# Scratch output of the ScalarE reductions (junk) and the waits around peak_w and sum_row

A Trainium2 kernel in raw Bass, reviewed for correctness before it was run.

## The reference

~~~python
import numpy as np
import jax
import jax.numpy as jnp
def _softmax(x, axis=-1):
    return jax.nn.softmax(x, axis=axis)
def _gelu(x):
    return jax.nn.gelu(x, approximate=True)
def _silu(x):
    return jax.nn.silu(x)
def _sigmoid(x):
    return jax.nn.sigmoid(x)
def _layernorm(x, axis=-1, eps=1e-05):
    m = jnp.mean(x, axis=axis, keepdims=True)
    v = jnp.var(x, axis=axis, keepdims=True)
    return (x - m) / jnp.sqrt(v + eps)
def _scatter_add(tgt, idx, src, axis=0):
    return tgt.at[idx].add(src)
def _segment_sum(src, seg, n):
    return jax.ops.segment_sum(src, seg, n)
kernel_name = 'mk_xattn_ffn_d1_seqx_r4_3669d0'
def setup_inputs(seed: int=0):
    np.random.seed(seed)
    _w = jnp.asarray
    def _rec_inputs():
        import jax
        import jax.numpy as jnp
        _rk = jax.random.key(seed)
        x = -0.000125 + 0.9999 * jax.random.normal(jax.random.fold_in(_rk, 1), (2, 512, 1024), jnp.float32)
        _lenS = 512 - jax.random.randint(jax.random.fold_in(_rk, 7), (2,), 0, max(1, 512 // 4) + 1, jnp.int32)
        _lenS2 = 1024 - jax.random.randint(jax.random.fold_in(_rk, 8), (2,), 0, max(1, 1024 // 4) + 1, jnp.int32)
        _ctx_4096P = jax.random.normal(jax.random.fold_in(_rk, 11), (2, 16, 1024), jnp.float32)
        _ctx_4096c = jax.random.dirichlet(jax.random.fold_in(_rk, 511), 0.3 * jnp.ones((16,), jnp.float32), (2, 1024))
        _ctx_4096t = jnp.einsum('bsk,bkd->bsd', _ctx_4096c, _ctx_4096P)
        _ctx_4096t = _ctx_4096t * jax.lax.rsqrt(jnp.mean(jnp.square(_ctx_4096t)) + 1e-12) * 0.953939
        ctx_4096 = -5.72187e-05 + 0.999849 * (_ctx_4096t + 0.3 * jax.random.normal(jax.random.fold_in(_rk, 611), (2, 1024, 1024), jnp.float32))
        return (x, ctx_4096)
    x, ctx_4096 = _rec_inputs()
    def _L0_xattn_setup():
        import jax, jax.numpy as jnp
        import numpy as np
        QMIN = 0.0
        QMAX = 255.0
        def fake_quant(x, scale, zp):
            s = scale.reshape(())
            z = zp.reshape(())
            q = jnp.clip(jnp.round(x / s + z), QMIN, QMAX)
            return (q - z) * s
        key = jax.random.key(seed)
        k1, k2 = jax.random.split(key)
        B, M, K, N = (4, 512, 1024, 1024)
        x1 = jax.random.normal(k1, (B, M, K), dtype=jnp.float32)
        x2 = jax.random.normal(k2, (B, K, N), dtype=jnp.float32)
        x1_scale = jnp.full((1,), 8.0 / 255.0, dtype=jnp.float32)
        x1_zp = jnp.full((1,), 128.0, dtype=jnp.float32)
        x2_scale = jnp.full((1,), 8.0 / 255.0, dtype=jnp.float32)
        x2_zp = jnp.full((1,), 128.0, dtype=jnp.float32)
        return {'x1': x1, 'x2': x2, 'x1_scale': x1_scale, 'x1_zp': x1_zp, 'x2_scale': x2_scale, 'x2_zp': x2_zp}
    _L0_xattn_all = _L0_xattn_setup()
    _L0_xattn_in = {k: v for k, v in _L0_xattn_all.items() if k in ('x1_scale', 'x1_zp', 'x2_scale', 'x2_zp')}
    del _L0_xattn_all
    def _L0_ffn_setup():
        import jax, jax.numpy as jnp
        import numpy as np
        D_IN = 1024
        D_OUT = 1024
        RANK = 16
        NUM_EXPERTS = 8
        TOP_K = 2
        SCALING = 32.0 / RANK
        key = jax.random.key(seed)
        ks = jax.random.split(key, 6)
        x = jax.random.normal(ks[0], (4, 512, D_IN), dtype=jnp.float32)
        W_base = jax.random.normal(ks[1], (D_OUT, D_IN), dtype=jnp.float32) * (1.0 / np.sqrt(D_IN))
        b_base = jax.random.normal(ks[2], (D_OUT,), dtype=jnp.float32) * 0.01
        W_router = jax.random.normal(ks[3], (NUM_EXPERTS, D_IN), dtype=jnp.float32) * 0.01
        A_stack = jax.random.uniform(ks[4], (NUM_EXPERTS, RANK, D_IN), dtype=jnp.float32, minval=-1.0, maxval=1.0) * (1.0 / np.sqrt(D_IN))
        B_stack = jax.random.normal(ks[5], (NUM_EXPERTS, D_OUT, RANK), dtype=jnp.float32) * 0.02
        return {'x': x, 'W_base': W_base, 'b_base': b_base, 'W_router': W_router, 'A_stack': A_stack, 'B_stack': B_stack}
    _L0_ffn_all = _L0_ffn_setup()
    _L0_ffn_in = {k: v for k, v in _L0_ffn_all.items() if k in ('W_base', 'b_base', 'W_router', 'A_stack', 'B_stack')}
    del _L0_ffn_all
    return {'x': x, 'ctx_4096': ctx_4096, 'L0_xattn_x1_scale': _L0_xattn_in['x1_scale'], 'L0_xattn_x1_zp': _L0_xattn_in['x1_zp'], 'L0_xattn_x2_scale': _L0_xattn_in['x2_scale'], 'L0_xattn_x2_zp': _L0_xattn_in['x2_zp'], 'L0_ffn_W_base': _L0_ffn_in['W_base'], 'L0_ffn_b_base': _L0_ffn_in['b_base'], 'L0_ffn_W_router': _L0_ffn_in['W_router'], 'L0_ffn_A_stack': _L0_ffn_in['A_stack'], 'L0_ffn_B_stack': _L0_ffn_in['B_stack']}
def reference(x, ctx_4096, L0_xattn_x1_scale, L0_xattn_x1_zp, L0_xattn_x2_scale, L0_xattn_x2_zp, L0_ffn_W_base, L0_ffn_b_base, L0_ffn_W_router, L0_ffn_A_stack, L0_ffn_B_stack):
    import jax
    import jax.numpy as jnp
    def _L0_xattn_ref(x1, x2, x1_scale, x1_zp, x2_scale, x2_zp):
        import jax, jax.numpy as jnp
        import numpy as np
        QMIN = 0.0
        QMAX = 255.0
        def fake_quant(x, scale, zp):
            s = scale.reshape(())
            z = zp.reshape(())
            q = jnp.clip(jnp.round(x / s + z), QMIN, QMAX)
            return (q - z) * s
        q1 = fake_quant(x1, x1_scale, x1_zp)
        q2 = fake_quant(x2, x2_scale, x2_zp)
        return jnp.matmul(q1, q2)
    def _L0_ffn_ref(x, W_base, b_base, W_router, A_stack, B_stack):
        import jax, jax.numpy as jnp
        import numpy as np
        D_IN = 1024
        D_OUT = 1024
        RANK = 16
        NUM_EXPERTS = 8
        TOP_K = 2
        SCALING = 32.0 / RANK
        orig_shape = x.shape
        xf = x.reshape(-1, D_IN)
        logits = xf @ W_router.T
        probs = jax.nn.softmax(logits, axis=-1)
        topk_p, topk_i = jax.lax.top_k(probs, TOP_K)
        topk_p = topk_p / jnp.sum(topk_p, axis=-1, keepdims=True)
        combine = jnp.sum(jax.nn.one_hot(topk_i, NUM_EXPERTS, dtype=xf.dtype) * topk_p[..., None], axis=1)
        h = jnp.einsum('nd,erd->ner', xf, A_stack)
        h = h * combine[..., None]
        lora_out = jnp.einsum('ner,eor->no', h, B_stack) * SCALING
        base_out = xf @ W_base.T + b_base
        out = base_out + lora_out
        return out.reshape(orig_shape[:-1] + (D_OUT,))
    x = x + _L0_xattn_ref(_layernorm(x, axis=-1), ctx_4096, L0_xattn_x1_scale, L0_xattn_x1_zp, L0_xattn_x2_scale, L0_xattn_x2_zp)
    x = x + _L0_ffn_ref(_layernorm(x, axis=-1), L0_ffn_W_base, L0_ffn_b_base, L0_ffn_W_router, L0_ffn_A_stack, L0_ffn_B_stack)
    return x
_drawn_inputs = setup_inputs
def setup_inputs(seed=0):
    import zlib
    import numpy as np
    out = dict(_drawn_inputs(seed))
    spreads = {}
    factors = {'L0_ffn_b_base': 64.0,
     'L0_ffn_W_router': 8.0,
     'L0_ffn_A_stack': 8.0,
     'L0_ffn_B_stack': 8.0}
    for name, (base, spread) in spreads.items():
        noise = np.random.default_rng([zlib.crc32(name.encode()), seed]).standard_normal(out[name].shape)
        drawn = base * np.exp(spread * noise) if base else spread * noise
        out[name] = jnp.asarray(drawn.astype(out[name].dtype))
    for name, factor in factors.items():
        out[name] = (out[name] * factor).astype(out[name].dtype)
    return out
~~~

## The kernel before

This version failed with a data race:

~~~text
RaceCondition: Single-core race (core 0)
WRITE(junk) without proper synchronization with prior op WRITE(junk) which is Activation instruction #21, but this WRITE is only synchronized with Activation instructions through #13.
Prior Instruction I-209 : ACT Activation wait:S[stage_in0]>=48 out=[dt.bfloat16@junk_set:[[1024, 128], [1, 1024]], dt.float32@peak_set+2:[[10, 128], [1, 1]]] in=[dt.float32@stage_set:[[8192, 128], [1, 1024]], 0, 1, 0] func=ActivationFunctionType.Abs  update:S[w_peak_act]++1
Current Instruction I-211 : ACT Activation wait:S[stage_in1]>=48 out=[dt.bfloat16@junk_set:[[1024, 128], [1, 1024]], dt.float32@peak_set+3:[[10, 128], [1, 1]]] in=[dt.float32@stage_set+1024:[[8192, 128], [1, 1024]], 0, 1, 0] func=ActivationFunctionType.Abs  update:S[w_peak_act]++1
~~~

~~~python
from contextlib import ExitStack
import concourse.bass as bass
from concourse import mybir
P = 128
ALU = mybir.AluOpType
ACT = mybir.ActivationFunctionType
AX = mybir.AxisListType
F32 = mybir.dt.float32
F32R = mybir.dt.float32r
F16 = mybir.dt.float16
BF16 = mybir.dt.bfloat16
U8 = mybir.dt.uint8
I32 = mybir.dt.int32
U32 = mybir.dt.uint32
OFFSET = 1024.0
OFFSET_PAIR = 0x64006400
MIDDLE = 128.0
EPS = 1e-5
Y_SCALE = 1024.0
W_TOP = 16384.0
FLOOR = 1e-30
EXPONENT = 0x7F800000
RSQRT_SEED = float(0x5F3759DF)
SCALING = 2.0
def xattn_ffn(nc, x, ctx_kv, quant, w_t, bias, ar_t, b_t, out):
    B, S, D = x.shape
    T = B * S // P
    K = D // P
    ER = b_t.shape[0]
    EX = 8
    RANK = ER // EX
    AR = ar_t.shape[1] // K
    H = 512
    NH = D // H
    N = B * K
    WARM_UP = 24
    RING = 8
    TB = T // B
    assert ER == P and AR == ER + EX and NH == 2 and K == RING and T == 8 and B == 2
    x_tiles = x.rearrange("b (t p) d -> (b t) p d", p=P)
    out_tiles = out.rearrange("b (t p) d -> (b t) p d", p=P)
    ctx_tiles = ctx_kv.rearrange("b (k p) n -> (b k) p n", p=P)
    w_tiles = w_t.rearrange("(k p) n -> k p n", p=P)
    with ExitStack() as stack:
        def sb(name, shape, dt):
            return stack.enter_context(nc.sbuf_tensor(name, shape, dt))
        def sem(name):
            return stack.enter_context(nc.semaphore(name))
        xs = sb("xs", [P, T, D], F32)
        stage = sb("stage", [P, RING, D], F32)
        a2 = sb("a2", [P, N, D], F16)
        a1 = sb("a1", [P, T, D], F16)
        a1_t = sb("a1_t", [P, 4, K, P], F16)
        corr = sb("corr", [P, B, D], F32)
        bias_sb = sb("bias_sb", [P, D], F32)
        b_raw = sb("b_raw", [P, D], F32)
        w_hi = sb("w_hi", [P, K, D], F16)
        w_lo = sb("w_lo", [P, K, D], F16)
        ar_raw = sb("ar_raw", [P, K, AR], F32)
        ar_hi = sb("ar_hi", [P, K, AR], F16)
        ar_lo = sb("ar_lo", [P, K, AR], F16)
        b_hi = sb("b_hi", [P, D], F32R)
        b_lo = sb("b_lo", [P, D], F32R)
        y = sb("y", [P, D], F32)
        yt_hi = sb("yt_hi", [P, 2, K, P], F16)
        yt_lo = sb("yt_lo", [P, 2, K, P], F16)
        junk = sb("junk", [P, D], BF16)
        hc = sb("hc", [P, ER], F32)
        hct_hi = sb("hct_hi", [P, P], F32R)
        hct_lo = sb("hct_lo", [P, P], F32R)
        ident = sb("ident", [P, P], F32)
        ident16 = sb("ident16", [P, P], F16)
        ones16 = sb("ones16", [P, 3 * P], F16)
        ones_b = sb("ones_b", [P, P], BF16)
        diag = sb("diag", [P, 3, P], BF16)
        expert_i = sb("expert_i", [P, EX], I32)
        expert = sb("expert", [P, EX], F32)
        prm = sb("prm", [P, 4], F32)
        inv_s = sb("inv_s", [P, 4], F32)
        con = sb("con", [P, 16], F32)
        con_i = sb("con_i", [P, 1], I32)
        bn = sb("bn", [P, 2, 2, 6], F32)
        mv = sb("mv", [P, 2, 2], F32)
        rsq = sb("rsq", [P, 5, 2], F32)
        peak = sb("peak", [P, 2 + K], F32)
        top_w = sb("top_w", [P, 1], F32)
        power = sb("power", [P, 3], F32)
        scale = sb("scale", [P, 3], F32)
        ar_undo = sb("ar_undo", [P, 1], F32)
        q_scale = sb("q_scale", [P, T], F32)
        q_bias = sb("q_bias", [P, T], F32)
        rowsum = sb("rowsum", [P, T], F32)
        row_term = sb("row_term", [P, T], F32)
        y_scale = sb("y_scale", [P, 2], F32)
        y_bias = sb("y_bias", [P, 2], F32)
        top = sb("top", [P, 8], F32)
        top_i = sb("top_i", [P, 8], U32)
        top_f = sb("top_f", [P, 8], F32)
        gate = sb("gate", [P, 8], F32)
        c1 = sb("c1", [P, EX], F32)
        c2 = sb("c2", [P, EX], F32)
        cw = sb("cw", [P, EX], F32)
        ps = stack.enter_context(nc.psum_tensor("ps", [P, 8, H], F32))
        (s12, d1, z2c, col_scale, col_bias, row_scale, row_shift, centre_1, minus_centre, d1s, den_scale,
         w_undo, ratio) = (con[:, i:i + 1] for i in range(13))
        def s1_bank(t):
            return 4 * (t // 2 % 2) + 2 * (t % 2)
        def a1_bank(t):
            return 4 * (t // 2 % 2) + t % 2
        def yt_banks(t):
            return slice(2, 4) if t == 0 else slice(6, 8)
        def low_bytes(tile):
            return tile.bitcast(U8)[:, 0:2 * D:2]
        COLSUM_BANK = 6
        PEAK_BANK = 6
        PEAK_W_BANK = 0
        OUT_BANK = [0, 4]
        AR_BANK = 2
        HCT = slice(256, 256 + P)
        LAST_PIECES = ((0, H), (H, H + H // 2), (H + H // 2, D))
        MAX_ON_ACT = (0, 1, 2, 4, 6)
        MAX_ON_DVE = (3, 5, 7)
        quant_in = sem("quant_in")
        x_in = [sem(f"x_in{t}") for t in range(T)]
        stage_in = [sem(f"stage_in{r}") for r in range(RING)]
        ar_in, b_in, bias_in = sem("ar_in"), sem("b_in"), sem("bias_in")
        stored = sem("stored")
        ident_ready, iota_ready, ident16_ready, ones_ready = (sem(n) for n in ("ident_ready", "iota_ready",
                                                                              "ident16_ready", "ones_ready"))
        a1_filled, a1_rest_filled, a2_filled = sem("a1_filled"), sem("a1_rest_filled"), sem("a2_filled")
        consts_ready = sem("consts_ready")
        vec_step = sem("vec_step")
        x_quantised = sem("x_quantised")
        a1_transposed, a1t_ready = sem("a1_transposed"), sem("a1t_ready")
        ctx_ready = sem("ctx_ready")
        stage1_done, x1_summed = sem("stage1_done"), sem("x1_summed")
        colsum_done, corr_ready, x1_ready = sem("colsum_done"), sem("corr_ready"), sem("x1_ready")
        rows_summed = sem("rows_summed")
        ar_diag_ready, ar_peaks_done = sem("ar_diag_ready"), sem("ar_peaks_done")
        ar_scale_ready, ar_hi_ready, ar_lo_ready = sem("ar_scale_ready"), sem("ar_hi_ready"), sem("ar_lo_ready")
        w_peak_act = sem("w_peak_act")
        w_diag_ready, w_peaks_done, w_scale_ready = sem("w_diag_ready"), sem("w_peaks_done"), sem("w_scale_ready")
        w_hi_ready, w_lo_ready = sem("w_hi_ready"), sem("w_lo_ready")
        b_hi_ready, b_lo_ready = sem("b_hi_ready"), sem("b_lo_ready")
        y_scaled, y_ready, y_transposed = sem("y_scaled"), sem("y_ready"), sem("y_transposed")
        first_half_hi, first_half_lo = sem("first_half_hi"), sem("first_half_lo")
        yt_hi_ready, yt_lo_ready = sem("yt_hi_ready"), sem("yt_lo_ready")
        ar_done = sem("ar_done")
        gate_diff, gate_exp, hc_ready = sem("gate_diff"), sem("gate_exp"), sem("hc_ready")
        hc_transposed, hct_hi_ready, hct_lo_ready = sem("hc_transposed"), sem("hct_hi_ready"), sem("hct_lo_ready")
        out_done, bias_added, out_summed = sem("out_done"), sem("bias_added"), sem("out_summed")
        def staged(n):
            return stage_in[n % RING], 16 * (n // RING + 1)
        block = stack.enter_context(nc.Block())
        @block.sync
        def _(sp):
            def load_x(t):
                sp.dma_start(xs[:, t, :], x_tiles[t]).then_inc(x_in[t], 16)
            def load_staged(n):
                if n >= RING:
                    sp.wait_ge(ctx_ready, n - RING + 1)
                src = ctx_tiles[n] if n < N else w_tiles[n - N]
                sp.dma_start(stage[:, n % RING, :], src).then_inc(stage_in[n % RING], 16)
            load_x(0)
            load_x(1)
            for n in range(4):
                load_staged(n)
            load_x(2)
            load_x(3)
            load_staged(4)
            load_staged(5)
            load_x(4)
            load_x(5)
            load_staged(6)
            load_staged(7)
            load_staged(8)
            load_staged(9)
            load_x(6)
            load_x(7)
            for n in range(10, N):
                load_staged(n)
            sp.dma_start(ar_raw[:, :, :].rearrange("p k c -> p (k c)"), ar_t).then_inc(ar_in, 16)
            for n in range(N, N + K):
                load_staged(n)
            sp.dma_start(b_raw[:, :], b_t).then_inc(b_in, 16)
            sp.dma_start(bias_sb[:, :], bias.partition_broadcast(P)).then_inc(bias_in, 16)
            for t in range(T - 1):
                sp.wait_ge(out_summed, t + 1)
                sp.dma_start(out_tiles[t], xs[:, t, :]).then_inc(stored, 16)
            for i, (start, end) in enumerate(LAST_PIECES):
                sp.wait_ge(out_summed, T + i)
                sp.dma_start(out_tiles[T - 1][:, start:end], xs[:, T - 1, start:end]).then_inc(stored, 16)
            sp.wait_ge(stored, 16 * (T - 1 + len(LAST_PIECES)))
        @block.gpsimd
        def _(pool):
            def fill(tile):
                return nc.gpsimd.memset(tile.rearrange("p t d -> p (t d)").bitcast(U32), OFFSET_PAIR)
            def add_corr(t):
                pool.wait_ge(x1_summed, t + 1)
                pool.wait_ge(corr_ready, t // TB + 1)
                nc.gpsimd.tensor_tensor(xs[:, t, :], xs[:, t, :], corr[:, t // TB, :], ALU.add).then_inc(x1_ready, 1)
            nc.gpsimd.memset(ident[:, :], 0.0).then_inc(ident_ready, 1)
            pool.wait_ge(ident_ready, 1)
            nc.gpsimd.affine_select(out=ident[:, :], in_=ident[:, :], compare_op=ALU.not_equal, fill=1.0,
                                    base=0, pattern=[[-1, P]], channel_multiplier=1).then_inc(ident_ready, 1)
            for first, last in ((0, 2), (2, 4), (4, 8)):
                fill(a2[:, first:last, :]).then_inc(a2_filled, 1)
            nc.gpsimd.iota(expert_i[:, :], pattern=[[1, EX]], base=0, channel_multiplier=0).then_inc(iota_ready, 1)
            fill(a2[:, 8:16, :]).then_inc(a2_filled, 1)
            fill(a1[:, 4:8, :]).then_inc(a1_rest_filled, 1)
            for t in range(T):
                add_corr(t)
        @block.scalar
        def _(act):
            def quantise_ctx(n):
                if n in (0, 2, 4, 8):
                    act.wait_ge(a2_filled, {0: 1, 2: 2, 4: 3, 8: 4}[n])
                act.wait_ge(*staged(n))
                nc.scalar.activation(low_bytes(a2[:, n, :]), stage[:, n % RING, :], ACT.Identity,
                                     bias=prm[:, 3:4], scale=inv_s[:, 2:3]).then_inc(ctx_ready, 1)
            def make_corr(b):
                act.wait_ge(colsum_done, b + 1)
                nc.scalar.activation(corr[:, b, :].rearrange("p (h n) -> p h n", h=NH),
                                     ps[:, COLSUM_BANK:COLSUM_BANK + NH, :], ACT.Identity,
                                     bias=col_bias, scale=col_scale).then_inc(corr_ready, 1)
            def sum_row(t):
                act.wait_ge(x_quantised, t + 1)
                nc.scalar.activation(junk[:, :], a1[:, t, :], ACT.Copy, bias=-OFFSET - MIDDLE,
                                     accum_out=rowsum[:, t:t + 1]).then_inc(rows_summed, 1)
            def peak_w(k):
                act.wait_ge(*staged(N + k))
                nc.scalar.activation(junk[:, :], stage[:, k, :], ACT.Abs,
                                     accum_out=peak[:, 2 + k:3 + k]).then_inc(w_peak_act, 1)
            def split_ar():
                act.wait_ge(ar_scale_ready, 1)
                for cols, i in ((slice(0, ER), 0), (slice(ER, AR), 1)):
                    nc.scalar.activation(ar_hi[:, :, cols], ar_raw[:, :, cols], ACT.Identity,
                                         scale=scale[:, i:i + 1]).then_inc(ar_hi_ready, 1)
            def split_w(k):
                act.wait_ge(*staged(N + k))
                act.wait_ge(w_scale_ready, 1)
                nc.scalar.activation(w_hi[:, k, :], stage[:, k, :], ACT.Identity,
                                     scale=scale[:, 2:3]).then_inc(w_hi_ready, 1)
            def split_b():
                act.wait_ge(b_in, 16)
                nc.scalar.activation(b_hi[:, :], b_raw[:, :], ACT.Copy).then_inc(b_hi_ready, 1)
            def make_y(t):
                p = t % 2
                act.wait_ge(y_scaled, t + 1)
                if t > 0:
                    act.wait_ge(y_transposed, t)
                nc.scalar.activation(y[:, :], xs[:, t, :], ACT.Identity, bias=y_bias[:, p:p + 1],
                                     scale=y_scale[:, p:p + 1]).then_inc(y_ready, 1)
            def split_first_yt():
                act.wait_ge(y_transposed, 1)
                for h, ready in ((0, first_half_hi), (1, yt_hi_ready)):
                    nc.scalar.activation(yt_hi[:, 0, h * K // 2:(h + 1) * K // 2, :].rearrange("p k c -> p (k c)"),
                                         ps[:, 2 + h, :], ACT.Copy).then_inc(ready, 1)
            def split_yt(t):
                act.wait_ge(y_transposed, t + 1)
                nc.scalar.activation(yt_hi[:, t % 2, :, :].rearrange("p (h k) c -> p h (k c)", h=2),
                                     ps[:, yt_banks(t), :], ACT.Copy).then_inc(yt_hi_ready, 1)
            def gate_weight(t):
                act.wait_ge(gate_diff, t + 1)
                nc.scalar.activation(gate[:, 1:2], gate[:, 0:1], ACT.Exp, scale=ar_undo[:, 0:1]).then_inc(gate_exp, 1)
            def split_hct(t):
                act.wait_ge(hc_transposed, t + 1)
                nc.scalar.activation(hct_hi[:, :], ps[:, AR_BANK, HCT], ACT.Copy).then_inc(hct_hi_ready, 1)
            act.dma_start(prm[:, :], quant.partition_broadcast(P)).then_inc(quant_in, 16)
            act.wait_ge(ones_ready, 1)
            nc.scalar.activation(gate[:, 0:1], ones16[:, 0:1], ACT.Copy)
            act.wait_ge(quant_in, 16)
            act.wait_ge(consts_ready, 1)
            for n in range(9):
                quantise_ctx(n)
            make_corr(0)
            for n in range(9, N):
                quantise_ctx(n)
            make_y(0)
            peak_w(0)
            peak_w(1)
            split_ar()
            peak_w(2)
            make_corr(1)
            peak_w(4)
            peak_w(6)
            split_first_yt()
            split_w(0)
            split_w(1)
            split_w(2)
            make_y(1)
            split_w(3)
            split_w(4)
            split_w(5)
            gate_weight(0)
            split_w(6)
            split_w(7)
            split_b()
            split_yt(1)
            split_hct(0)
            sum_row(0)
            sum_row(1)
            for t in range(1, T):
                if t + 1 < T:
                    make_y(t + 1)
                gate_weight(t)
                if t + 1 < T:
                    sum_row(t + 1)
                split_hct(t)
                if t + 1 < T:
                    split_yt(t + 1)
        @block.vector
        def _(dve):
            steps = [0]
            def then(ins):
                steps[0] += 1
                ins.then_inc(vec_step, 1)
                dve.wait_ge(vec_step, steps[0])
            def statistics(t, p):
                nc.vector.bn_stats(bn[:, p, 0, :], xs[:, t, 0:H])
                return nc.vector.bn_stats(bn[:, p, 1, :], xs[:, t, H:D])
            def inverse_roots(slots):
                def each(step):
                    for p in slots:
                        last = step(p)
                    then(last)
                def at(i, p):
                    return rsq[:, i, p:p + 1]
                def var(p):
                    return mv[:, p, 1:2]
                each(lambda p: nc.vector.bn_aggr(mv[:, p, :], bn[:, p, :, :].rearrange("p a b -> p (a b)")))
                for p in slots:
                    nc.vector.tensor_scalar(at(0, p), var(p), EPS, 0.5, ALU.add, ALU.mult)
                each(lambda p: nc.vector.tensor_scalar(at(1, p), var(p), EPS, None, ALU.add))
                each(lambda p: nc.vector.tensor_scalar(at(2, p).bitcast(I32), at(1, p).bitcast(I32), -0.5, RSQRT_SEED,
                                                       ALU.mult, ALU.add))
                for i in range(3):
                    old, new = at(2 + i % 2, slots[0]), at(3 - i % 2, slots[0])
                    each(lambda p, i=i: nc.vector.tensor_scalar(at(4, p), at(2 + i % 2, p), at(2 + i % 2, p), at(0, p),
                                                                ALU.mult, ALU.mult))
                    each(lambda p, i=i: nc.vector.tensor_scalar(at(3 - i % 2, p), at(4, p), -1.5, at(2 + i % 2, p),
                                                                ALU.add, ALU.mult))
                return [at(3, p) for p in slots]
            def statistics_x(t):
                dve.wait_ge(x_in[t], 16)
                return statistics(t, t % 2)
            def scale_x(t):
                for p, minus_r in enumerate(inverse_roots([0, 1])):
                    nc.vector.tensor_scalar(q_scale[:, t + p:t + p + 1], minus_r, -1.0, inv_s[:, 0:1],
                                            ALU.mult, ALU.mult)
                    last = nc.vector.tensor_scalar(rsq[:, 0, p:p + 1], mv[:, p, 0:1], minus_r, inv_s[:, 0:1],
                                                   ALU.mult, ALU.mult)
                then(last)
                for p in range(2):
                    last = nc.vector.tensor_scalar(q_bias[:, t + p:t + p + 1], rsq[:, 0, p:p + 1], prm[:, 1:2], None,
                                                   ALU.add)
                then(last)
            def quantise_x(t):
                if t == 4:
                    dve.wait_ge(a1_rest_filled, 1)
                nc.vector.tensor_scalar(low_bytes(a1[:, t, :]), xs[:, t, :], q_scale[:, t:t + 1],
                                        q_bias[:, t:t + 1], ALU.mult, ALU.add).then_inc(x_quantised, 1)
            def prepare_pair(t):
                statistics_x(t)
                then(statistics_x(t + 1))
                scale_x(t)
                quantise_x(t)
                quantise_x(t + 1)
            def take_a1t(t):
                dve.wait_ge(a1_transposed, t + 1)
                if t >= 4:
                    dve.wait_ge(stage1_done, t - 3)
                nc.vector.tensor_scalar(a1_t[:, t % 4, :, :].rearrange("p k c -> p (k c)"),
                                        ps[:, a1_bank(t), :].bitcast(F16), minus_centre, None,
                                        ALU.add).then_inc(a1t_ready, 1)
            def sum_x1(t):
                dve.wait_ge(stage1_done, t + 1)
                dve.wait_ge(x_quantised, t + 1)
                nc.vector.scalar_tensor_tensor(
                    out=xs[:, t, :].rearrange("p (h n) -> p h n", h=NH),
                    in0=ps[:, s1_bank(t):s1_bank(t) + 2, :], scalar=s12,
                    in1=xs[:, t, :].rearrange("p (h n) -> p h n", h=NH),
                    op0=ALU.mult, op1=ALU.add).then_inc(x1_summed, 1)
            def scale_y(tiles):
                for t in tiles:
                    dve.wait_ge(x1_ready, t + 1)
                    if t >= 2:
                        dve.wait_ge(y_ready, t - 1)
                    last = statistics(t, t % 2)
                then(last)
                slots = [t % 2 for t in tiles]
                for p, minus_r in zip(slots, inverse_roots(slots)):
                    nc.vector.tensor_scalar(y_scale[:, p:p + 1], minus_r, -Y_SCALE, None, ALU.mult)
                    last = nc.vector.tensor_scalar(y_bias[:, p:p + 1], mv[:, p, 0:1], minus_r, Y_SCALE,
                                                   ALU.mult, ALU.mult)
                last.then_inc(y_scaled, len(tiles))
            def spread(peaks, i):
                return nc.vector.tensor_scalar(diag[:, i, :], ident16[:, :], peaks, None, ALU.mult)
            def to_powers(first, last):
                some = slice(first, last)
                then(nc.vector.tensor_scalar(power[:, some], power[:, some], FLOOR, None, ALU.max))
                then(nc.vector.tensor_scalar(power[:, some].bitcast(I32), power[:, some].bitcast(I32), EXPONENT, None,
                                             ALU.bitwise_and))
                then(nc.vector.reciprocal(scale[:, some], power[:, some]))
            def peaks_ar():
                dve.wait_ge(ar_in, 16)
                nc.vector.tensor_reduce(peak[:, 0:1], ar_raw[:, :, 0:ER], AX.XY, ALU.max, apply_absolute_value=True)
                then(nc.vector.tensor_reduce(peak[:, 1:2], ar_raw[:, :, ER:AR], AX.XY, ALU.max,
                                             apply_absolute_value=True))
                spread(peak[:, 0:1], 0)
                spread(peak[:, 1:2], 1).then_inc(ar_diag_ready, 1)
            def scale_ar():
                dve.wait_ge(ar_peaks_done, 1)
                then(nc.vector.tensor_reduce(power[:, 0:2], ps[:, PEAK_BANK, 0:2 * P].rearrange("p (g n) -> p g n", g=2),
                                             AX.X, ALU.max))
                to_powers(0, 2)
                nc.vector.tensor_scalar(ar_undo[:, :], power[:, 1:2], 1.0 / (W_TOP * Y_SCALE), None, ALU.mult)
                nc.vector.tensor_scalar(ratio, scale[:, 0:1], 1.0 / SCALING, None, ALU.mult)
                then(nc.vector.tensor_scalar(scale[:, 0:2], scale[:, 0:2], W_TOP, None, ALU.mult))
                nc.vector.memset(top[:, 0:1], 0.0).then_inc(ar_scale_ready, 1)
            def split_ar():
                dve.wait_ge(ar_hi_ready, 2)
                for cols, i in ((slice(0, ER), 0), (slice(ER, AR), 1)):
                    nc.vector.scalar_tensor_tensor(out=ar_lo[:, :, cols], in0=ar_raw[:, :, cols],
                                                   scalar=scale[:, i:i + 1], in1=ar_hi[:, :, cols],
                                                   op0=ALU.mult, op1=ALU.subtract).then_inc(ar_lo_ready, 1)
            def peak_w(k):
                dve.wait_ge(*staged(N + k))
                nc.vector.tensor_reduce(peak[:, 2 + k:3 + k], stage[:, k, :], AX.X, ALU.max, apply_absolute_value=True)
            def peaks_w():
                dve.wait_ge(w_peak_act, len(MAX_ON_ACT))
                then(nc.vector.tensor_reduce(top_w[:, :], peak[:, 2:2 + K], AX.X, ALU.max))
                spread(top_w[:, :], 2).then_inc(w_diag_ready, 1)
            def scale_w():
                dve.wait_ge(w_peaks_done, 1)
                then(nc.vector.tensor_reduce(power[:, 2:3], ps[:, PEAK_W_BANK, 0:P], AX.X, ALU.max))
                to_powers(2, 3)
                nc.vector.tensor_scalar(w_undo, power[:, 2:3], 1.0 / (W_TOP * Y_SCALE), None, ALU.mult)
                nc.vector.tensor_scalar(den_scale, power[:, 2:3], ratio, None, ALU.mult)
                then(nc.vector.tensor_scalar(scale[:, 2:3], scale[:, 2:3], W_TOP, None, ALU.mult))
                nc.vector.memset(top[:, 0:1], 0.0).then_inc(w_scale_ready, 1)
            def split_w(k):
                dve.wait_ge(w_hi_ready, k + 1)
                nc.vector.scalar_tensor_tensor(out=w_lo[:, k, :], in0=stage[:, k, :], scalar=scale[:, 2:3],
                                               in1=w_hi[:, k, :], op0=ALU.mult,
                                               op1=ALU.subtract).then_inc(w_lo_ready, 1)
            def split_b():
                dve.wait_ge(b_hi_ready, 1)
                nc.vector.tensor_tensor(b_lo[:, :], b_raw[:, :], b_hi[:, :].bitcast(F32),
                                        ALU.subtract).then_inc(b_lo_ready, 1)
            def split_first_yt():
                for h, hi_ready, lo_ready in ((0, first_half_hi, first_half_lo), (1, yt_hi_ready, yt_lo_ready)):
                    part = (slice(None), 0, slice(h * K // 2, (h + 1) * K // 2))
                    dve.wait_ge(hi_ready, 1)
                    nc.vector.tensor_tensor(yt_lo[part].rearrange("p k c -> p (k c)"), ps[:, 2 + h, :],
                                            yt_hi[part].rearrange("p k c -> p (k c)"),
                                            ALU.subtract).then_inc(lo_ready, 1)
            def split_yt(t):
                def halves(a):
                    return a.rearrange("p (h k) c -> p h (k c)", h=2)
                dve.wait_ge(yt_hi_ready, t + 1)
                nc.vector.tensor_tensor(halves(yt_lo[:, t % 2, :, :]), ps[:, yt_banks(t), :],
                                        halves(yt_hi[:, t % 2, :, :]), ALU.subtract).then_inc(yt_lo_ready, 1)
            def gate_tile(t):
                logits = ps[:, AR_BANK, ER:AR]
                dve.wait_ge(ar_done, t + 1)
                then(nc.vector.max(top[:, :], logits))
                nc.vector.tensor_scalar(gate[:, 0:1], top[:, 1:2], top[:, 0:1], None,
                                        ALU.subtract).then_inc(gate_diff, 1)
                then(nc.vector.max_index(top_i[:, :], top[:, :], logits))
                then(nc.vector.tensor_copy(top_f[:, :], top_i[:, :]))
                dve.wait_ge(gate_exp, t + 1)
                then(nc.vector.tensor_scalar(gate[:, 2:3], gate[:, 1:2], 1.0, den_scale, ALU.add, ALU.mult))
                then(nc.vector.reciprocal(gate[:, 3:4], gate[:, 2:3]))
                nc.vector.tensor_scalar(c1[:, :], expert[:, :], top_f[:, 0:1], gate[:, 3:4], ALU.is_equal, ALU.mult)
                then(nc.vector.tensor_scalar(gate[:, 4:5], gate[:, 1:2], gate[:, 3:4], None, ALU.mult))
                then(nc.vector.tensor_scalar(c2[:, :], expert[:, :], top_f[:, 1:2], gate[:, 4:5],
                                             ALU.is_equal, ALU.mult))
                then(nc.vector.tensor_tensor(cw[:, :], c1[:, :], c2[:, :], ALU.add))
                nc.vector.tensor_tensor(hc[:, :].rearrange("p (e r) -> p e r", e=EX),
                                        ps[:, AR_BANK, 0:ER].rearrange("p (e r) -> p e r", e=EX),
                                        cw[:, :].unsqueeze(2).to_broadcast([P, EX, RANK]),
                                        ALU.mult).then_inc(hc_ready, 1)
            def split_hct(t):
                dve.wait_ge(hct_hi_ready, t + 1)
                nc.vector.tensor_tensor(hct_lo[:, :], ps[:, AR_BANK, HCT], hct_hi[:, :].bitcast(F32),
                                        ALU.subtract).then_inc(hct_lo_ready, 1)
            def add_bias(t):
                dve.wait_ge(rows_summed, t + 1)
                then(nc.vector.tensor_scalar(row_term[:, t:t + 1], rowsum[:, t:t + 1], row_shift, row_scale,
                                             ALU.add, ALU.mult))
                dve.wait_ge(y_ready, t + 1)
                dve.wait_ge(bias_in, 16)
                nc.vector.scalar_tensor_tensor(out=xs[:, t, :], in0=xs[:, t, :], scalar=row_term[:, t:t + 1],
                                               in1=bias_sb[:, :], op0=ALU.add, op1=ALU.add).then_inc(bias_added, 1)
            def sum_out(t):
                dve.wait_ge(out_done, t + 1)
                dve.wait_ge(bias_added, t + 1)
                nc.vector.scalar_tensor_tensor(
                    out=xs[:, t, :].rearrange("p (h n) -> p h n", n=H),
                    in0=ps[:, OUT_BANK[t % 2]:OUT_BANK[t % 2] + NH, :], scalar=w_undo,
                    in1=xs[:, t, :].rearrange("p (h n) -> p h n", n=H),
                    op0=ALU.mult, op1=ALU.add).then_inc(out_summed, 1)
            nc.vector.memset(ones16[:, :], 1.0).then_inc(ones_ready, 1)
            nc.vector.memset(ones_b[:, :], 1.0).then_inc(ones_ready, 1)
            for first in (0, 2):
                nc.vector.memset(a1[:, first:first + 2, :].rearrange("p t d -> p (t d)").bitcast(U32),
                                 OFFSET_PAIR).then_inc(a1_filled, 1)
            dve.wait_ge(quant_in, 16)
            nc.vector.reciprocal(inv_s[:, 0:1], prm[:, 0:1])
            nc.vector.reciprocal(inv_s[:, 2:3], prm[:, 2:3]).then_inc(consts_ready, 1)
            nc.vector.tensor_scalar(s12, prm[:, 0:1], prm[:, 2:3], None, ALU.mult)
            nc.vector.tensor_scalar(z2c, prm[:, 3:4], OFFSET, None, ALU.add)
            then(nc.vector.tensor_scalar(centre_1, prm[:, 1:2], 0.0, 255.0, ALU.max, ALU.min))
            then(nc.vector.tensor_copy(con_i[:, :], centre_1))
            then(nc.vector.tensor_copy(centre_1, con_i[:, :]))
            nc.vector.tensor_scalar(minus_centre, centre_1, OFFSET, -1.0, ALU.add, ALU.mult)
            nc.vector.tensor_scalar(d1, centre_1, prm[:, 1:2], None, ALU.subtract)
            nc.vector.tensor_scalar(row_shift, centre_1, MIDDLE, -float(D), ALU.subtract, ALU.mult)
            then(nc.vector.tensor_scalar(row_scale, z2c, s12, -1.0, ALU.mult, ALU.mult))
            then(nc.vector.tensor_scalar(col_scale, d1, s12, None, ALU.mult))
            nc.vector.tensor_scalar(d1s, col_scale, z2c, -float(D), ALU.mult, ALU.mult)
            dve.wait_ge(a1_filled, 2)
            statistics_x(0)
            then(statistics_x(1))
            nc.vector.tensor_copy(col_bias, d1s).then_inc(consts_ready, 1)
            scale_x(0)
            quantise_x(0)
            quantise_x(1)
            dve.wait_ge(ident_ready, 2)
            nc.vector.tensor_copy(ident16[:, :], ident[:, :]).then_inc(ident16_ready, 1)
            take_a1t(0)
            take_a1t(1)
            prepare_pair(2)
            take_a1t(2)
            take_a1t(3)
            prepare_pair(4)
            sum_x1(0)
            sum_x1(1)
            take_a1t(4)
            take_a1t(5)
            prepare_pair(6)
            sum_x1(2)
            sum_x1(3)
            scale_y((0, 1))
            take_a1t(6)
            take_a1t(7)
            peaks_ar()
            scale_ar()
            peak_w(3)
            split_ar()
            sum_x1(4)
            sum_x1(5)
            peak_w(5)
            peak_w(7)
            peaks_w()
            scale_w()
            split_first_yt()
            split_w(0)
            split_w(1)
            split_w(2)
            sum_x1(6)
            sum_x1(7)
            split_w(3)
            split_w(4)
            dve.wait_ge(iota_ready, 1)
            then(nc.vector.tensor_copy(expert[:, :], expert_i[:, :]))
            gate_tile(0)
            split_w(5)
            split_w(6)
            split_w(7)
            split_b()
            split_yt(1)
            split_hct(0)
            add_bias(0)
            scale_y((2,))
            for t in range(1, T):
                gate_tile(t)
                sum_out(t - 1)
                split_hct(t)
                add_bias(t)
                if t + 2 < T:
                    scale_y((t + 2,))
                if t + 1 < T:
                    split_yt(t + 1)
            last = T - 1
            dve.wait_ge(bias_added, T)
            for start, end in LAST_PIECES:
                dve.wait_ge(out_done, T + start // H)
                nc.vector.scalar_tensor_tensor(
                    out=xs[:, last, start:end],
                    in0=ps[:, OUT_BANK[1] + start // H, start % H:start % H + end - start],
                    scalar=w_undo, in1=xs[:, last, start:end],
                    op0=ALU.mult, op1=ALU.add).then_inc(out_summed, 1)
        @block.tensor
        def _(pe):
            def transpose_a1(t):
                pe.wait_ge(x_quantised, t + 1)
                if t >= 4:
                    pe.wait_ge(x1_summed, 1 if t < 6 else 3)
                bank = ps[:, a1_bank(t), :].bitcast(F16)
                for k in range(K):
                    last = nc.tensor.transpose(bank[:, k * P:(k + 1) * P], a1[:, t, k * P:(k + 1) * P], ident16[:, :])
                last.then_inc(a1_transposed, 1)
            def column_sums(b, k):
                pe.wait_ge(ctx_ready, b * K + k + 1)
                for h in range(NH):
                    last = nc.tensor.matmul(ps[:, COLSUM_BANK + h, :], ones16[:, 0:P],
                                            a2[:, b * K + k, h * H:(h + 1) * H], start=k == 0, stop=k == K - 1)
                if k == K - 1:
                    last.then_inc(colsum_done, 1)
            def product(t, k):
                n = t // TB * K + k
                pe.wait_ge(ctx_ready, n + 1)
                for h in range(NH):
                    last = nc.tensor.matmul(ps[:, s1_bank(t) + h, :], a1_t[:, t % 4, k, :],
                                            a2[:, n, h * H:(h + 1) * H], start=k == 0, stop=k == K - 1)
                if k == K - 1:
                    last.then_inc(stage1_done, 1)
            def transpose_y(t):
                pe.wait_ge(y_ready, t + 1)
                bank = yt_banks(t).start
                for k in range(K):
                    last = nc.tensor.transpose(ps[:, bank + k // 4, (k % 4) * P:(k % 4 + 1) * P],
                                               y[:, k * P:(k + 1) * P], ident[:, :])
                last.then_inc(y_transposed, 1)
            def transpose_hc(t):
                pe.wait_ge(hc_ready, t + 1)
                nc.tensor.transpose(ps[:, AR_BANK, HCT], hc[:, :], ident[:, :]).then_inc(hc_transposed, 1)
            def narrow(t):
                dst = ps[:, AR_BANK, 0:AR]
                p = t % 2
                for k in range(K):
                    nc.tensor.matmul(dst, yt_hi[:, p, k, :], ar_hi[:, k, :], start=k == 0, stop=False)
                    nc.tensor.matmul(dst, yt_hi[:, p, k, :], ar_lo[:, k, :], start=False, stop=False)
                    last = nc.tensor.matmul(dst, yt_lo[:, p, k, :], ar_hi[:, k, :], start=False, stop=k == K - 1)
                last.then_inc(ar_done, 1)
            def lora(t, halves=range(NH), stop=False):
                pe.wait_ge(hct_lo_ready, t + 1)
                for part, rhs in ((hct_hi, b_hi), (hct_hi, b_lo), (hct_lo, b_hi)):
                    for h in halves:
                        ins = nc.tensor.matmul(ps[:, OUT_BANK[t % 2] + h, :], part[:, :], rhs[:, h * H:(h + 1) * H],
                                               start=False, stop=stop and part is hct_lo)
                if stop:
                    ins.then_inc(out_done, 1)
            def wide(t, k, stop, halves=range(NH)):
                p = t % 2
                hi, lo = yt_hi[:, p, k, :], yt_lo[:, p, k, :]
                for part, rhs in ((hi, w_hi), (hi, w_lo), (lo, w_hi)):
                    for h in halves:
                        ins = nc.tensor.matmul(ps[:, OUT_BANK[p] + h, :], part, rhs[:, k, h * H:(h + 1) * H],
                                               start=k == 0 and part is hi and rhs is w_hi, stop=stop and part is lo)
                if stop:
                    ins.then_inc(out_done, 1)
            pe.wait_ge(ones_ready, 2)
            for _ in range(WARM_UP):
                nc.tensor.matmul(ps[:, COLSUM_BANK, 0:3 * P], ones16[:, 0:P], ones16[:, :], start=True, stop=True)
            column_sums(0, 0)
            column_sums(0, 1)
            pe.wait_ge(ident16_ready, 1)
            transpose_a1(0)
            transpose_a1(1)
            column_sums(0, 2)
            pe.wait_ge(a1t_ready, 2)
            for k in range(K):
                product(0, k)
                product(1, k)
                if k >= 3:
                    column_sums(0, k)
                if k == 5:
                    transpose_a1(2)
                if k == 6:
                    transpose_a1(3)
            pe.wait_ge(a1t_ready, 4)
            for k in range(4):
                product(2, k)
            pe.wait_ge(corr_ready, 1)
            for k in range(K):
                if k >= 4:
                    product(2, k)
                product(3, k)
                if k == 5:
                    transpose_a1(4)
                if k == 6:
                    transpose_a1(5)
            pe.wait_ge(a1t_ready, 6)
            pe.wait_ge(x1_summed, 2)
            for k in range(K):
                product(4, k)
                product(5, k)
                if k == 5:
                    transpose_a1(6)
                if k == 6:
                    transpose_a1(7)
            pe.wait_ge(x1_summed, 4)
            pe.wait_ge(ar_diag_ready, 1)
            nc.tensor.matmul(ps[:, PEAK_BANK, 0:2 * P], ones_b[:, :], diag[:, 0:2, :].rearrange("p g n -> p (g n)"),
                             start=True, stop=True).then_inc(ar_peaks_done, 1)
            pe.wait_ge(a1t_ready, 8)
            for k in range(4):
                product(6, k)
            pe.wait_ge(ar_scale_ready, 1)
            for k in range(K):
                column_sums(1, k)
            for k in range(4, K):
                product(6, k)
            pe.wait_ge(corr_ready, 2)
            for k in range(K):
                product(7, k)
                if k == 2:
                    pe.wait_ge(x1_summed, 6)
                    transpose_y(0)
                if k == 4:
                    pe.wait_ge(w_diag_ready, 1)
                    nc.tensor.matmul(ps[:, PEAK_W_BANK, 0:P], ones_b[:, :], diag[:, 2, :],
                                     start=True, stop=True).then_inc(w_peaks_done, 1)
            pe.wait_ge(first_half_lo, 1)
            for k in range(K):
                if k == K // 2:
                    pe.wait_ge(yt_lo_ready, 1)
                pe.wait_ge(w_lo_ready, k + 1)
                wide(0, k, False)
                if k == 1:
                    pe.wait_ge(yt_lo_ready, 1)
                    pe.wait_ge(ar_lo_ready, 2)
                    narrow(0)
                if k == 4:
                    pe.wait_ge(x1_summed, 8)
                    transpose_y(1)
                if k == 6:
                    transpose_hc(0)
            pe.wait_ge(b_lo_ready, 1)
            lora(0, stop=True)
            for t in range(1, T - 1):
                pe.wait_ge(yt_lo_ready, t + 1)
                narrow(t)
                if t >= 2:
                    pe.wait_ge(out_summed, t - 1)
                for k in range(K):
                    wide(t, k, k == K - 1)
                    if k == 2:
                        transpose_hc(t)
                    if k == 3:
                        transpose_y(t + 1)
                    if k == 5:
                        lora(t)
            last = T - 1
            pe.wait_ge(yt_lo_ready, T)
            narrow(last)
            pe.wait_ge(out_summed, last - 1)
            for h in range(NH):
                for k in range(K):
                    wide(last, k, False, [h])
                    if h == 0 and k == 5:
                        transpose_hc(last)
                lora(last, [h], stop=True)
def kernel(x, ctx_4096, L0_xattn_x1_scale, L0_xattn_x1_zp, L0_xattn_x2_scale, L0_xattn_x2_zp,
           L0_ffn_W_base, L0_ffn_b_base, L0_ffn_W_router, L0_ffn_A_stack, L0_ffn_B_stack):
    import numpy as np
    import concourse.bacc as bacc
    from concourse.bass_utils import run_bass_kernel_spmd as run
    D = x.shape[-1]
    experts, rank, _ = L0_ffn_A_stack.shape
    ar = np.concatenate([np.reshape(L0_ffn_A_stack, (experts * rank, D)), np.asarray(L0_ffn_W_router)])
    ar = np.transpose(np.reshape(ar.T, (D // P, P, experts * rank + experts)), (1, 0, 2))
    arrays = {
        "x": x, "ctx_kv": ctx_4096,
        "quant": np.concatenate([np.reshape(v, (1,)) for v in (L0_xattn_x1_scale, L0_xattn_x1_zp,
                                                               L0_xattn_x2_scale, L0_xattn_x2_zp)]),
        "w_t": np.transpose(L0_ffn_W_base), "bias": L0_ffn_b_base,
        "ar_t": np.reshape(ar, (P, -1)),
        "b_t": np.reshape(np.transpose(L0_ffn_B_stack, (0, 2, 1)), (experts * rank, D)),
    }
    arrays = {name: np.ascontiguousarray(a) for name, a in arrays.items()}
    nc = bacc.Bacc("TRN2", target_bir_lowering=False, num_devices=1)
    args = {name: nc.dram_tensor(f"in_{name}", a.shape, mybir.dt.from_np(a.dtype), kind="ExternalInput").ap()
            for name, a in arrays.items()}
    args["out"] = nc.dram_tensor("out_dram", x.shape, F32, kind="ExternalOutput").ap()
    xattn_ffn(nc, **args)
    result = run(nc, [{f"in_{name}": a for name, a in arrays.items()}], core_ids=[0])
    return result.results[0]["out_dram"]
~~~

## The change

The ScalarE passes `peak_w` and `sum_row` are wanted only for their `accum_out`; their elementwise result goes to a scratch tile, `junk`. The change gives `junk` two halves, used in turn, so that consecutive passes of one kind never write the same bytes. A pass that comes back to a half first waits on `w_peak_act` or `rows_summed`, which shows that the pass two earlier has finished. `sum_row` also waits for all five weight passes before it takes over the tile.

~~~diff
--- before.py
+++ after.py
@@ -63,9 +63,9 @@
         b_lo = sb("b_lo", [P, D], F32R)
         y = sb("y", [P, D], F32)
         yt_hi = sb("yt_hi", [P, 2, K, P], F16)
         yt_lo = sb("yt_lo", [P, 2, K, P], F16)
-        junk = sb("junk", [P, D], BF16)
+        junk = sb("junk", [P, 2, D], BF16)
         hc = sb("hc", [P, ER], F32)
         hct_hi = sb("hct_hi", [P, P], F32R)
         hct_lo = sb("hct_lo", [P, P], F32R)
         ident = sb("ident", [P, P], F32)
@@ -224,13 +224,19 @@
                                      ps[:, COLSUM_BANK:COLSUM_BANK + NH, :], ACT.Identity,
                                      bias=col_bias, scale=col_scale).then_inc(corr_ready, 1)
             def sum_row(t):
                 act.wait_ge(x_quantised, t + 1)
-                nc.scalar.activation(junk[:, :], a1[:, t, :], ACT.Copy, bias=-OFFSET - MIDDLE,
+                act.wait_ge(w_peak_act, len(MAX_ON_ACT))
+                if t >= 2:
+                    act.wait_ge(rows_summed, t - 1)
+                nc.scalar.activation(junk[:, t % 2, :], a1[:, t, :], ACT.Copy, bias=-OFFSET - MIDDLE,
                                      accum_out=rowsum[:, t:t + 1]).then_inc(rows_summed, 1)
             def peak_w(k):
                 act.wait_ge(*staged(N + k))
-                nc.scalar.activation(junk[:, :], stage[:, k, :], ACT.Abs,
+                i = MAX_ON_ACT.index(k)
+                if i >= 2:
+                    act.wait_ge(w_peak_act, i - 1)
+                nc.scalar.activation(junk[:, i % 2, :], stage[:, k, :], ACT.Abs,
                                      accum_out=peak[:, 2 + k:3 + k]).then_inc(w_peak_act, 1)
             def split_ar():
                 act.wait_ge(ar_scale_ready, 1)
                 for cols, i in ((slice(0, ER), 0), (slice(ER, AR), 1)):
~~~

## The check

The check is the build for the chip, then a run in the instruction-level simulator with its race detector on. The run must end, and the outputs must be finite and agree with the reference within bounds. The ways it can end:

A. it passes
B. a data race: two accesses to the same memory (SBUF, PSUM or DRAM) that nothing orders, a PSUM bank conflict among them
C. a semaphore race: a wait that different increments can meet, or an increment or clear that is not ordered with a wait and can change what the wait sees
D. deadlock or hang: instructions wait on each other for ever, whether the build finds the cycle, the simulator stops, or the run times out
E. NaN or inf turns up in an output or on the way
F. wrong values: finite, but they differ from the reference by more than the check allows
G. a read of memory that was never written or still holds another tile's data, or an access out of bounds
H. the build refuses the kernel: no space, an operand or instruction that the hardware rules do not allow, or a check of the builder such as low-precision accumulation
I. the chip stops the program with an error

## The review, before the run

**What the old report shows.** Here the detector asks for a semaphore even between two instructions of one engine, ScalarE. Activation #21 and the next write of `junk` were in program order, yet it counted only #13 as seen. That fits the transitive path: the load of `stage[1]` with n=17 waits for `ctx_ready` >= 10, which is the tenth `quantise_ctx`. Any same-engine dependency without a wait is therefore suspect.

**junk, weight passes.** `MAX_ON_ACT` is (0, 1, 2, 4, 6), so i runs 0 to 4 and the halves go 0, 1, 0, 1, 0.
- k=2 waits `w_peak_act` >= 1, k=4 waits >= 2, and k=6 waits >= 3.
- Each wait covers the previous writer of that half. Only ScalarE increments this semaphore, in order. Safe.

**junk, row sums.** Every `sum_row` waits `w_peak_act` >= 5, and all five increments come earlier in the ScalarE stream, so it cannot hang. `sum_row(t)` for t >= 2 waits `rows_summed` >= t-1, which covers t-2. Safe through t=7.

**Space.** `junk` grows from 2048 to 4096 bytes per partition. The large tensors sum to about 209,400 bytes and the 27 small ones add about 1 KiB when padded to 32 bytes. That is below about 208 KiB, though with only about 2,400 bytes left.

**peak, the least trusted place.** `peak[:, 2:10]` has two writers. ScalarE writes columns for k = 0, 1, 2, 4, 6 and VectorE for k = 3, 5, 7. The reader is VectorE's `peaks_w`:
- `dve.wait_ge(w_peak_act, len(MAX_ON_ACT))` orders the five ScalarE columns.
- VectorE's own `peak_w` is `nc.vector.tensor_reduce(peak[:, 2 + k:3 + k], ...)`, with neither `then(...)` nor `then_inc`.
- The stream runs `peak_w(5)`, `peak_w(7)`, `peaks_w()`. The reduce that reads `peak[:, 2:2 + K]` directly follows the one that writes `peak[:, 9]`.
- No indirect path helps. ScalarE's `peak_w(6)` has waited on loads, `ar_scale_ready` and `colsum_done`, none of which comes after VectorE's `peak_w(7)`.

Everywhere else, a VectorE result read by VectorE goes through `then` or another semaphore wait, as in `peaks_ar`, where the second reduce is wrapped. The Trainium skill's VectorE page says a same-engine read after write is not made safe by the drain and can read a stale `[P,1]` statistic. The old run stopped at `peak_w(1)` on ScalarE, before VectorE could reach `peaks_w`, which needs all five ScalarE passes. This place had never been examined.

**A weaker suspect.** In `scale_ar`, `ratio` reads `scale[:, 0:1]` and the next instruction overwrites `scale[:, 0:2]` without a wait. That is a same-engine write after read, which the detector may tolerate. If it does not, the class of failure is the same.

**Other VectorE chains.** `inverse_roots`, `to_powers`, `gate_tile` and `add_bias` use `then` between dependent steps. `sum_out` waits `bias_added`, and `sum_x1` waits `x_quantised`. Safe.

**Semaphores.** `staged(N + k)` gives 48 for every ring slot, matching three loads each. The final `stored` wait is 16 × 10 for ten stores. No new wait depends on a later instruction of its own stream.

**Numerics.** `accum_out` adds, so the ScalarE entries are sums of |w| and the others are maxima. A sum is still an upper bound. It only lowers the power-of-two scale (to about 1024 for row sums near 25), and the fp16 hi/lo split keeps ample precision. `w_undo` and `den_scale` use the same power.

**Repair.** Wrap VectorE's `peak_w(7)` in `then(...)`. In-order completion then covers k = 3 and k = 5 as well.

Chances: A 9%, B 82%, C 1%, D 2%, E 1%, F 2%, G 1%, H 2%, I 0%.

Forecast: B.

## The result

The version failed with a data race.

~~~text
RaceCondition: Single-core race (core 0)
WRITE(scale) without proper synchronization with prior op READ(scale) which is DVE instruction #197, but this WRITE is only synchronized with DVE instructions through #195.
Prior Instruction I-654 : DVE TensorScalarPtr out=[dt.float32@con_set+12:[[16, 128], [1, 1]]] in=[dt.float32@scale_set:[[3, 128], [1, 1]], 0.5] op0=AluOpType.mult reverse0=False op1=AluOpType.bypass reverse1=False apply_transpose=False is_tensor_scalar_addr=False is_scalar_tensor_tensor=False is_tensor_tensor_scan=False negate_second_output=False 
Current Instruction I-655 : DVE TensorScalarPtr out=[dt.float32@scale_set:[[3, 128], [1, 2]]] in=[dt.float32@scale_set:[[3, 128], [1, 2]], 16384] op0=AluOpType.mult reverse0=False op1=AluOpType.bypass reverse1=False apply_transpose=False is_tensor_scalar_addr=False is_scalar_tensor_tensor=False is_tensor_tensor_scan=False negate_second_output=False  update:S[vec_step]++1
~~~

## The repair

A later version passed the same check. Against the failing version:

~~~diff
--- before.py
+++ after.py
@@ -138,7 +138,7 @@
         rows_summed = sem("rows_summed")
         ar_diag_ready, ar_peaks_done = sem("ar_diag_ready"), sem("ar_peaks_done")
         ar_scale_ready, ar_hi_ready, ar_lo_ready = sem("ar_scale_ready"), sem("ar_hi_ready"), sem("ar_lo_ready")
-        w_peak_act = sem("w_peak_act")
+        w_peak_act, w_peak_vec = sem("w_peak_act"), sem("w_peak_vec")
         w_diag_ready, w_peaks_done, w_scale_ready = sem("w_diag_ready"), sem("w_peaks_done"), sem("w_scale_ready")
         w_hi_ready, w_lo_ready = sem("w_hi_ready"), sem("w_lo_ready")
         b_hi_ready, b_lo_ready = sem("b_hi_ready"), sem("b_lo_ready")
@@ -421,9 +421,9 @@
                                              AX.X, ALU.max))
                 to_powers(0, 2)
                 nc.vector.tensor_scalar(ar_undo[:, :], power[:, 1:2], 1.0 / (W_TOP * Y_SCALE), None, ALU.mult)
-                nc.vector.tensor_scalar(ratio, scale[:, 0:1], 1.0 / SCALING, None, ALU.mult)
-                then(nc.vector.tensor_scalar(scale[:, 0:2], scale[:, 0:2], W_TOP, None, ALU.mult))
-                nc.vector.memset(top[:, 0:1], 0.0).then_inc(ar_scale_ready, 1)
+                then(nc.vector.tensor_scalar(ratio, scale[:, 0:1], 1.0 / SCALING, None, ALU.mult))
+                nc.vector.tensor_scalar(scale[:, 0:2], scale[:, 0:2], W_TOP, None, ALU.mult).then_inc(ar_scale_ready, 1)
+                dve.wait_ge(ar_scale_ready, 1)
             def split_ar():
                 dve.wait_ge(ar_hi_ready, 2)
                 for cols, i in ((slice(0, ER), 0), (slice(ER, AR), 1)):
@@ -432,9 +432,11 @@
                                                    op0=ALU.mult, op1=ALU.subtract).then_inc(ar_lo_ready, 1)
             def peak_w(k):
                 dve.wait_ge(*staged(N + k))
-                nc.vector.tensor_reduce(peak[:, 2 + k:3 + k], stage[:, k, :], AX.X, ALU.max, apply_absolute_value=True)
+                nc.vector.tensor_reduce(peak[:, 2 + k:3 + k], stage[:, k, :], AX.X, ALU.max,
+                                        apply_absolute_value=True).then_inc(w_peak_vec, 1)
             def peaks_w():
                 dve.wait_ge(w_peak_act, len(MAX_ON_ACT))
+                dve.wait_ge(w_peak_vec, len(MAX_ON_DVE))
                 then(nc.vector.tensor_reduce(top_w[:, :], peak[:, 2:2 + K], AX.X, ALU.max))
                 spread(top_w[:, :], 2).then_inc(w_diag_ready, 1)
             def scale_w():
@@ -443,8 +445,8 @@
                 to_powers(2, 3)
                 nc.vector.tensor_scalar(w_undo, power[:, 2:3], 1.0 / (W_TOP * Y_SCALE), None, ALU.mult)
                 nc.vector.tensor_scalar(den_scale, power[:, 2:3], ratio, None, ALU.mult)
-                then(nc.vector.tensor_scalar(scale[:, 2:3], scale[:, 2:3], W_TOP, None, ALU.mult))
-                nc.vector.memset(top[:, 0:1], 0.0).then_inc(w_scale_ready, 1)
+                nc.vector.tensor_scalar(scale[:, 2:3], scale[:, 2:3], W_TOP, None, ALU.mult).then_inc(w_scale_ready, 1)
+                dve.wait_ge(w_scale_ready, 1)
             def split_w(k):
                 dve.wait_ge(w_hi_ready, k + 1)
                 nc.vector.scalar_tensor_tensor(out=w_lo[:, k, :], in0=stage[:, k, :], scalar=scale[:, 2:3],
~~~

## Which parts matter

Each of these was run through the same check:

- only the part of the repair at lines 141 to 141 (from `w_peak_act = sem("w_peak_act")`) of the failing version: failed with a data race, as before
- only the part of the repair at lines 424 to 426 (from `nc.vector.tensor_scalar(ratio, scale[:, 0:1], 1.0 / SCALING, None, ALU`) of the failing version: failed with a data race ("RaceCondition: Single-core race (core 0) / READ(peak) without proper synchronization with prior op WRITE(peak) which is DVE instruction #199, but this READ is only synchronized with DVE instructions through #198. / Prior Instruction I-659 : DVE TensorReduce wait:S[stage_in3]>=48 out=[dt.float32@peak_set+5:[[10, 128], [1, 1]]] in=[dt.float32@stage_set+3072:[[8192, 128], [1, 1024]]] op=AluOpType.max axis=AxisListType.X apply_absolute_value=True ")
- only the part of the repair at lines 446 to 447 (from `then(nc.vector.tensor_scalar(scale[:, 2:3], scale[:, 2:3], W_TOP, None`) of the failing version: failed with a data race, as before
- the repair without its part at lines 424 to 426 (from `nc.vector.tensor_scalar(ratio, scale[:, 0:1], 1.0 / SCALING, None, ALU`) of the failing version: failed with a data race, as before
- the repair without its part at lines 435 to 438 (from `nc.vector.tensor_reduce(peak[:, 2 + k:3 + k], stage[:, k, :], AX.X, AL`) of the failing version: failed with a data race ("RaceCondition: Single-core race (core 0) / READ(peak) without proper synchronization with prior op WRITE(peak) which is DVE instruction #199, but this READ is only synchronized with DVE instructions through #198. / Prior Instruction I-659 : DVE TensorReduce wait:S[stage_in3]>=48 out=[dt.float32@peak_set+5:[[10, 128], [1, 1]]] in=[dt.float32@stage_set+3072:[[8192, 128], [1, 1024]]] op=AluOpType.max axis=AxisListType.X apply_absolute_value=True ")
- the repair without its part at lines 446 to 447 (from `then(nc.vector.tensor_scalar(scale[:, 2:3], scale[:, 2:3], W_TOP, None`) of the failing version: passed the check

## Why

**The fault.** It is in `scale_ar`, on the VectorE stream, in lines that the change did not touch:

- `nc.vector.tensor_scalar(ratio, scale[:, 0:1], 1.0 / SCALING, None, ALU.mult)`
- `then(nc.vector.tensor_scalar(scale[:, 0:2], scale[:, 0:2], W_TOP, None, ALU.mult))`

The first reads `scale[:, 0:1]` and the second overwrites it in place. No wait stands between them. The `then` on the second comes after the write, so it orders only later instructions.

**How the message comes about.** The operands identify both instructions. `con_set+12` is `ratio`, the thirteenth name cut from `con`, and 0.5 is `1.0 / SCALING`. The current instruction multiplies two columns by 16384, which is `W_TOP`.

The last completed wait before them is the `then` on `reciprocal` that ends `to_powers(0, 2)`. After it come `ar_undo`, `ratio` and the multiply. If `reciprocal` is #195, then `ar_undo` is #196 and `ratio` is #197. That matches "DVE instruction #197" against "only synchronized with DVE instructions through #195". It is a write after read on one engine, and the detector does not accept program order for it.

The earlier version stopped at ScalarE's second `peak_w`, so this report did not appear there. The repaired version keeps the two-half `junk` and passes, so the change itself is sound.

**What the repair does.** Lines 424 to 426 wrap the `ratio` instruction in `then`, so the multiply issues only after that read is known complete. This is real ordering, not silencing. The same part moves `ar_scale_ready` from a dummy `memset` onto the multiply and waits on it there. No run separates that move from the wrap.

**A second fault.** With only lines 424 to 426, the run fails on `READ(peak)`. The prior write is at `peak_set+5`, which is column 2 + 3, so VectorE's `peak_w(3)`. It is #199 and synchronisation reaches #198. That fits the repaired `scale_ar`, where the multiply is #198 and its wait comes just before.

The reader is the reduce in `peaks_w`, which waited only for ScalarE's `w_peak_act`. Lines 435 to 438 add an increment to each VectorE `peak_w` and a wait for three. Without that part the same `peak` report returns. Line 141 only declares the semaphore for it, and alone it changes nothing.

**What is unrelated.** Lines 446 to 447, in `scale_w`, replace a `then` and a `memset` by a direct increment and wait. The repair without them passes. There nothing else reads `scale[:, 2:3]` between `reciprocal` and the multiply.

**Smallest cure.** The runs show that line 141, lines 424 to 426 and lines 435 to 438 pass together. Wrapping `ratio` in `then` and keeping the old `memset`, or replacing the new semaphore by `then` on `peak_w(7)`, is not run.

## On a chip

For the reported write after read on `scale`, nothing shown says that a chip would go wrong; the skill's VectorE page measures stale data only for reads after writes, and it says that a next op waits for the pipe to empty, but also that a next op which is not held starts earlier, so the drain proves nothing here. The second fault could do harm: the reduce in `peaks_w` directly follows `peak_w(7)`, and that page reports stale results when one VectorE op reads what the previous one just wrote without a semaphore. Neither was run on a chip.

## The review in hindsight

The forecast B was right, but the ranking of the two places was inverted. The reported race is the one filed under "A weaker suspect", with the words "a same-engine write after read, which the detector may tolerate". The place called least trusted, `peak` in `peaks_w`, is a real fault, but later: it showed only once `scale_ar` was repaired.

The assumption left unchecked was that the detector might treat a write after read more kindly than a read after write. The report already printed was a same-engine write after write, so it was not limited to stale reads. With no evidence of an exemption, stream order should have decided: `scale_ar()` stands before `peak_w(3)` and well before `peaks_w()`.

One sentence was too narrow as well. "Everywhere else, a VectorE result read by VectorE goes through `then`" covers only reads of results, and left the overwriting of operands to one short paragraph.

The proposed repair, wrapping `peak_w(7)` alone, does not touch `scale`. The run with the repair's `peak` part but without lines 424 to 426 still failed as before, so it would not have been enough.

## What to carry to other kernels

In hand-synchronised code under this race detector, check all three orders between instructions of one engine: read after write, write after write and write after read. An in-place update needs a wait or an explicit drain that shows every earlier reader of its operand to have finished; a wait placed after the update orders only what follows. After repairing one race, walk every engine's stream again, because the report names only the first: here `junk` hid `scale`, and `scale` hid `peak`.
